# A change to a kernel

A Trainium2 kernel in Tile for eight cores. Each change is traced through the code before it is run; then its result is given, and at the end why.

## The inputs

From the reference program:

~~~python
kernel_name = 'mk_hybrid_d1_jaxref_r8_d49a73'
~~~

The reference program's inputs, by name, type and shape, before any split over the cores:

~~~text
L0_attn_a_x: bfloat16 [1, 1024, 256]
L0_attn_a_Wq: bfloat16 [256, 256]
L0_attn_a_bq: bfloat16 [256]
L0_attn_a_Bq: bfloat16 [16, 256]
L0_attn_a_Aq: bfloat16 [256, 16]
L0_attn_a_Wk: bfloat16 [256, 256]
L0_attn_a_bk: bfloat16 [256]
L0_attn_a_Bk: bfloat16 [16, 256]
L0_attn_a_Ak: bfloat16 [256, 16]
L0_attn_a_Wv: bfloat16 [256, 256]
L0_attn_a_bv: bfloat16 [256]
L0_attn_a_Bv: bfloat16 [16, 256]
L0_attn_a_Av: bfloat16 [256, 16]
L0_attn_a_Wo: bfloat16 [256, 256]
L0_attn_a_bo: bfloat16 [256]
L0_attn_a_Bo: bfloat16 [16, 256]
L0_attn_a_Ao: bfloat16 [256, 16]
L0_attn_b_Wqkv: bfloat16 [256, 16, 48]
L0_attn_b_bqkv: bfloat16 [16, 48]
L0_attn_b_Wout: bfloat16 [16, 16, 256]
L0_attn_b_bout: bfloat16 [256]
L0_ffn_w1: bfloat16 [1024, 256]
L0_ffn_b1: bfloat16 [1024]
L0_ffn_w2: bfloat16 [256, 1024]
L0_ffn_b2: bfloat16 [256]
~~~

## The kernel

This version passes the check below.

~~~python
from concourse import mybir
import concourse.bass as bass
from concourse.masks import make_identity
F32 = mybir.dt.float32
BF = mybir.dt.bfloat16
H16 = mybir.dt.float16
AF = mybir.ActivationFunctionType
ALU = mybir.AluOpType
AX = mybir.AxisListType
ET = mybir.EngineType
ALL = [list(range(8))]
C8 = ("core_a", "core_b", "hbm")
EXPSET = "natural_log_exp_and_others"
def input_shard_spec():
    spec = {f"L0_attn_a_W{n}": (C8, None) for n in "qkv"}
    spec |= {f"L0_attn_a_A{n}": (C8, None) for n in "qkv"}
    spec |= {f"L0_attn_a_b{n}": (C8,) for n in "qkv"}
    spec["L0_ffn_w1"] = (C8, None)
    spec["L0_ffn_w2"] = (None, C8)
    return spec
def kernel(tc, ins, outs):
    with tc.sbuf_pool(name="sb", bufs=1) as sb, tc.sbuf_pool(name="wk", bufs=2) as wk, tc.psum_pool(name="ps", bufs=1) as ps:
        body(tc, ins, outs, sb, wk, ps)
def body(tc, ins, outs, sb, wk, ps):
    nc = tc.nc
    out = outs[0]
    x = ins["L0_attn_a_x"][0]
    a = lambda k: ins["L0_attn_a_" + k]
    b = lambda k: ins["L0_attn_b_" + k]
    f = lambda k: ins["L0_ffn_" + k]
    S_ = lambda shape, dt=F32, nm="S": ps.tile(shape, dt, tag="S", bufs=2, name=nm)
    U_ = lambda shape, dt=F32, nm="U": ps.tile(shape, dt, tag="U", bufs=3, name=nm)
    V_ = lambda shape, dt=F32, nm="V": ps.tile(shape, dt, tag="V", bufs=1, name=nm)
    PE, ACT, DVE, POOL = nc.tensor, nc.scalar, nc.vector, nc.gpsimd
    xs = [sb.tile([128, k, 256], BF, name=f"x{c}") for c, k in enumerate((2, 2, 4))]
    xtile = lambda n: xs[min(n // 2, 2)][:, n % 2 if n < 4 else n - 4]
    astk = sb.tile([96, 48], BF, name="astk")
    wstk = sb.tile([96, 256], BF, name="wstk")
    bstk = sb.tile([48, 256], BF, name="bstk")
    bqk = sb.tile([128, 2], BF, name="bqk")
    bv1 = sb.tile([128, 32], BF, name="bv1")
    w1s = sb.tile([128, 256], BF, name="w1s")
    w2s = sb.tile([128, 2, 128], BF, name="w2s")
    wof = sb.tile([128, 2, 256], BF, name="wof")
    bof = sb.tile([128, 256], BF, name="bof")
    aos = sb.tile([128, 2, 16], BF, name="aos")
    b1r = sb.tile([128, 128], BF, name="b1r")
    br = sb.tile([128, 256], BF, name="br")
    bvr = sb.tile([128, 128], BF, name="bvr")
    wv = sb.tile([128, 2, 16, 16], BF, name="wv")
    wout = sb.tile([128, 2, 256], BF, name="wout")
    xo = sb.tile([128, 256], BF, name="xo")
    idb = sb.tile([128, 128], BF, name="idb")
    xv = x.rearrange("(p n) d -> p n d", n=8)
    sem = {k: tc.alloc_semaphore("ld_" + k) for k in ("w", "a", "b", "x0", "x1", "x2", "f", "o", "m")}
    sched = tc.manual_schedule(engines={ET.PE, ET.Activation, ET.DVE, ET.Pool})
    with sched:
        DVE.memset(astk[:], 0.0)
        warm = sb.tile([128, 512], H16, name="warm")
        DVE.memset(warm[:], 0.0)
        DVE.memset(b1r[:], 0.0)
        DVE.memset(br[:], 0.0)
        DVE.memset(bof[:], 0.0)
        DVE.memset(bvr[:], 0.0)
        DVE.memset(bqk[:], 0.0)
        for r in (32, 96):
            DVE.memset(bqk[r : r + 1, 1:2], 1.0)
        with tc.tile_critical(name="loads", done={
            (sem["w"], 96): [wstk, bstk], (sem["a"], 48): [astk], (sem["b"], 80): [bqk, bv1],
            (sem["x0"], 16): [xs[0]], (sem["x1"], 16): [xs[1]], (sem["x2"], 16): [xs[2]],
            (sem["f"], 32): [w1s, w2s], (sem["o"], 48): [wof, bof, aos],
            (sem["m"], 16 * 8): [b1r, br, bvr, wv, wout],
        }):
            sy = nc.sync
            def ldx(c):
                sy.dma_start(out=xs[c][:], in_=xv[:, 2 * c : 2 * c + (2, 2, 4)[c], :]).then_inc(sem[f"x{c}"], 16)
            for i, n in enumerate("qkv"):
                POOL.dma_start(out=astk[32 * i : 32 * i + 32, 16 * i : 16 * i + 16], in_=a("A" + n)[:, :]).then_inc(sem["a"], 16)
            for c in range(3):
                ldx(c)
            for i, n in enumerate("qkv"):
                sy.dma_start(out=wstk[32 * i : 32 * i + 32, :], in_=a("W" + n)[:, :]).then_inc(sem["w"], 16)
            for i, n in enumerate("qkv"):
                sy.dma_start(out=bstk[16 * i : 16 * i + 16, :], in_=a("B" + n)[:, :]).then_inc(sem["w"], 16)
            for i, v in enumerate((a("bq"), a("bk"))):
                for h in range(2):
                    sy.dma_start(out=bqk[64 * h : 64 * h + 16, i : i + 1], in_=v[16 * h : 16 * h + 16].unsqueeze(1)).then_inc(sem["b"], 16)
            sy.dma_start(out=bv1[:], in_=a("bv")[:].unsqueeze(0).broadcast_to([128, 32])).then_inc(sem["b"], 16)
            sy.dma_start(out=w1s[:], in_=f("w1")[:, :]).then_inc(sem["f"], 16)
            sy.dma_start(out=w2s[:], in_=f("w2").rearrange("(m p) f -> p m f", p=128)).then_inc(sem["f"], 16)
            sy.dma_start(out=wof[:], in_=a("Wo").rearrange("(m p) f -> p m f", p=128)).then_inc(sem["o"], 16)
            sy.dma_start(out=bof[0:16, :], in_=a("Bo")[:, :]).then_inc(sem["o"], 16)
            sy.dma_start(out=aos[:], in_=a("Ao").rearrange("(m p) f -> p m f", p=128)).then_inc(sem["o"], 16)
            for m in range(2):
                sy.dma_start(out=wv[:, m], in_=b("Wqkv")[128 * m : 128 * m + 128, :, 32:48]).then_inc(sem["m"], 16)
            sy.dma_start(out=wout[:], in_=b("Wout").rearrange("(m h) d o -> (h d) m o", m=2)).then_inc(sem["m"], 16)
            sy.dma_start(out=b1r[0:8, :], in_=f("b1")[:].rearrange("(r f) -> r f", r=8)).then_inc(sem["m"], 16)
            for i, v in enumerate((a("bo"), f("b2"), b("bout"))):
                sy.dma_start(out=br[i : i + 1, :], in_=v[:].unsqueeze(0)).then_inc(sem["m"], 16)
            sy.dma_start(out=bvr[0:16, 0:16], in_=b("bqkv")[:, 32:48]).then_inc(sem["m"], 16)
        make_identity(nc, idb[:])
        ACT.preload_act_table_set(EXPSET)
        wt = sb.tile([128, 2, 6, 64], H16, name="wt")
        DVE.memset(wt[:], 0.0)
        mxb = sb.tile([128, 9, 128], H16, name="mxb")
        DVE.memset(mxb[:], 0.0)
        va = sb.tile([128, 8, 34], H16, name="va")
        for col in (0, 33):
            DVE.memset(va[:, :, col : col + 1], 1.0)
        def busy(k, bank=U_, rows=128):
            dm = bank([128, 512], F32, "dm")
            for _ in range(k):
                PE.matmul(dm[:], warm[0:rows, 0:128], warm[0:rows, :], start=True, stop=True)
        busy(8)
        epsb = sb.tile([128, 1], F32, name="epsb")
        DVE.memset(epsb[:], 1e-5)
        neg1 = sb.tile([128, 2, 1], F32, name="neg1")
        DVE.memset(neg1[:], -1.0)
        mone = sb.tile([128, 1], H16, name="mone")
        DVE.memset(mone[:], -1.0)
        ones = sb.tile([128, 128], H16, name="ones")
        POOL.memset(ones[:], 1.0)
        cneg = sb.tile([128, 128], H16, name="cneg")
        POOL.memset(cneg[:], -1.0 / 256.0)
        onesf = sb.tile([128, 128], F32, name="onesf")
        POOL.memset(onesf[:], 1.0 / 262144.0)
        idh = sb.tile([128, 128], H16, name="idh")
        ACT.copy(idh[:], idb[:])
        idf = sb.tile([128, 128], F32, name="idf")
        ids = sb.tile([96, 96], BF, name="ids")
        ACT.copy(ids[:], idb[0:96, 0:96])
        ACT.mul(ids[0:32, :], idb[0:32, 0:96], 0.25)
        v0 = V_([128, 512], F32, "v0")
        at_ps, wt_ps, cm_ps = v0[0:48, 0:96], v0[:, 96:288].rearrange("p (m c) -> p m c", m=2), v0[:, 288:384]
        at = sb.tile([48, 96], H16, name="at")
        wtr = sb.tile([128, 2, 96], H16, name="wtr")
        def wt1():
            PE.matmul(at_ps, astk[:], ids[:], start=True, stop=True)
            ACT.mul(at[:], at_ps, 0.5)
        def wt2():
            for m in range(2):
                PE.matmul(wt_ps[:, m], wstk[:, 128 * m : 128 * m + 128], ids[:], start=True, stop=False)
                PE.matmul(wt_ps[:, m], bstk[:, 128 * m : 128 * m + 128], at[:], start=False, stop=True)
            ACT.copy(wtr[:], wt_ps)
        def wt3():
            for m in range(2):
                PE.matmul(cm_ps, cneg[:], wtr[:, m, :], start=(m == 0), stop=(m == 1))
            g6 = lambda ap: ap.rearrange("p m (g k) -> p m g k", k=16)
            DVE.tensor_tensor(wt[:, :, :, 0:16], g6(wtr[:]), g6(cm_ps.unsqueeze(1).broadcast_to([128, 2, 96])), ALU.add)
            POOL.tensor_scalar(bqf[:, 0:1], bqk[:, 0:1], 0.25, None, ALU.mult)
            POOL.tensor_copy(bqf[:, 1:2], bqk[:, 1:2])
        bqf = sb.tile([128, 2], F32, name="bqf")
        xT = sb.tile([128, 2, 8, 128], H16, name="xT")
        dg = sb.tile([128, 8, 128], H16, name="dg")
        QT = sb.tile([128, 8, 128], H16, name="QT")
        KT = sb.tile([128, 8, 128], H16, name="KT")
        QaT = sb.tile([128, 8, 128], H16, name="QaT")
        mv = sb.tile([128, 8, 2], F32, name="mv")
        rs = sb.tile([128, 8], F32, name="rs")
        lnv = sb.tile([128, 8], F32, name="lnv")
        def stats(c):
            sts = [wk.tile([128, 6], F32, name="st", tag="st", bufs=4) for _ in range(2)]
            for j in range(2):
                n = 2 * c + j
                DVE.bn_stats(sts[j][:], xtile(n))
            for j in range(2):
                DVE.bn_aggr(mv[:, 2 * c + j, :], sts[j][:])
        def rstd(h):
            sl = slice(4 * h, 4 * h + 4)
            ACT.activation(lnv[:, sl], mv[:, sl, 1], AF.Ln, bias=epsb[:])
            ACT.activation(rs[:, sl], lnv[:, sl], AF.Exp, scale=-0.5)
        def diag(n, act):
            if act:
                ACT.activation(dg[:, n, :], idh[:], AF.Copy, scale=rs[:, n : n + 1])
            else:
                DVE.tensor_scalar(dg[:, n, :], idh[:], rs[:, n : n + 1], None, ALU.mult)
        def xTp(c):
            xp = U_([128, 2, 2, 128], F32, "xp")
            for j in range(2):
                n = 2 * c + j
                for m in range(2):
                    PE.matmul(xp[:, m, j], xtile(n)[:, 128 * m : 128 * m + 128], dg[:, n, :], start=True, stop=True)
            return xp
        def xTe(c, xp):
            ACT.copy(xT[:, :, 2 * c : 2 * c + 2], xp[:])
        def proj(bank, i, lo, hi):
            pr = bank([128, hi - lo, 128], F32, "pr")
            for m in range(2):
                PE.matmul(pr[:], wt[:, m, 2 * i : 2 * i + 2], xT[:, m, lo:hi], start=(m == 0), stop=(m == 1))
            return pr
        def proje(pr, i, lo, hi, act):
            dst = (QT, KT)[i][:, lo:hi]
            if act:
                ACT.activation(dst, pr[:], AF.Identity, bias=bqf[:, i : i + 1])
            else:
                DVE.tensor_scalar(dst, pr[:], bqf[:, i : i + 1], None, ALU.add)
        def vproj():
            v_ps = V_([128, 8, 32], F32, "v_ps")
            for n in range(8):
                for m in range(2):
                    PE.matmul(v_ps[:, n], xT[:, m, n], wt[:, m, 4:6, 0:16], start=(m == 0), stop=(m == 1))
            yield
            vt = sb.tile([128, 8, 32], F32, name="vt")
            ACT.copy(vt[:], v_ps[:])
            POOL.tensor_add(va[:, :, 1:33], vt[:], bv1[:].unsqueeze(1).broadcast_to([128, 8, 32]))
            yield
        aoT = sb.tile([128, 256], BF, name="aoT")
        POOL.memset(aoT[:], 0.0)
        def w_wo1():
            ao_ps = V_([16, 2, 128], F32, "ao_ps")
            for m in range(2):
                PE.matmul(ao_ps[:, m], aos[:, m, :], idb[:], start=True, stop=True)
            return ao_ps
        def w_wo1e(ao_ps):
            DVE.tensor_scalar(aoT[0:16, :], ao_ps[:].rearrange("p a b -> p (a b)"), 0.5, None, ALU.mult)
        def w_wo2():
            wo_ps = S_([128, 2, 256], F32, "wo_ps")
            for i in range(2):
                PE.matmul(wo_ps[:, i, :], bof[:, 128 * i : 128 * i + 128], aoT[:], start=(i == 0), stop=False)
            for i in range(2):
                for m in range(2):
                    PE.matmul(wo_ps[:, i, 128 * m : 128 * m + 128], wof[:, m, 128 * i : 128 * i + 128], idb[:], start=False, stop=(i == 1 and m == 1))
            DVE.tensor_copy(wom[:], wo_ps[:])
        stats(0)
        stats(1)
        rstd(0)
        wt1()
        busy(1)
        diag(0, True)
        diag(1, True)
        wt2()
        busy(2)
        x0 = xTp(0)
        stats(2)
        stats(3)
        diag(2, False)
        diag(3, False)
        rstd(1)
        diag(4, False)
        diag(5, False)
        wt3()
        x1 = xTp(1)
        busy(2, V_)
        xTe(0, x0)
        xTe(1, x1)
        diag(6, False)
        diag(7, False)
        x2 = xTp(2)
        x3 = xTp(3)
        k0 = proj(S_, 1, 0, 4)
        proje(k0, 1, 0, 4, False)
        xTe(2, x2)
        k1 = proj(U_, 1, 4, 6)
        xTe(3, x3)
        q0 = proj(S_, 0, 0, 2)
        k2 = proj(U_, 1, 6, 8)
        ao_ps = w_wo1()
        proje(k1, 1, 4, 6, True)
        proje(q0, 0, 0, 2, False)
        w_wo1e(ao_ps)
        proje(k2, 1, 6, 8, True)
        pid = nc.scalar.partition_id()
        nc.scalar.dma_start(out=xo[:], in_=xv[:, bass.ds(pid, 1), :].rearrange("p o d -> p (o d)"))
        obuf = sb.tile([128, 8, 34], F32, name="obuf")
        on = sb.tile([128, 8, 2, 16], H16, name="on")
        pts = {}
        hd = lambda h: slice(64 * h, 64 * h + 64)
        def S(n, h):
            s = S_([128, 1024], F32, "s")
            for c in range(2):
                PE.matmul(s[:, 512 * c : 512 * c + 512], QT[hd(h), n, :], KT[hd(h), 4 * c : 4 * c + 4, :], start=True, stop=True)
                yield
            i = 8 + n if h and n == 0 else n
            DVE.tensor_reduce(mxb[:, i, 64 * h + 32 : 64 * h + 33], s[:], AX.X, ALU.max, negate=True)
            yield
        def tr(n, h=None, fill=0):
            qa = U_([128, 512], F32, "qa")
            for _ in range(fill):
                PE.matmul(qa[:], warm[:, 0:128], warm[:], start=True, stop=True)
            PE.matmul(qa[:, 0:128], idh[:], QT[:, n, :], start=True, stop=False)
            PE.matmul(qa[:, 0:128], mxb[:, 8 + n if h else n, :], idh[:], start=False, stop=True)
            rows = slice(0, 128) if h is None else hd(h)
            ACT.copy(QaT[rows, n, :], qa[rows, 0:128])
        def ST(n, u):
            h, c = UNITS[n][u]
            s2 = U_([128, 4, 128], F32, "s2")
            for k in range(4):
                PE.matmul(s2[:, k, :], KT[hd(h), 4 * c + k, :], QaT[hd(h), n, :], start=True, stop=True)
            pts[n, u] = s2
        H0, H1 = ((0, 0), (0, 1)), ((1, 0), (1, 1))
        UNITS = [H0 + H1] + [H1 + H0] * 7
        def both(*gens):
            for _ in zip(*gens):
                pass
        def EX(n, u):
            pt = wk.tile([128, 4, 128], H16, name="pt", tag="pt", bufs=14)
            ACT.activation(pt[:], pts[n, u][:], AF.Exp)
            pts[n, u] = pt
        last = {}
        def O_(n):
            return last[n] if n >= 6 else v1[:, n % 2, 0:34]
        def PV(n, us):
            for u in us:
                h, c = UNITS[n][u]
                for k in range(4):
                    PE.matmul(O_(n)[:, 17 * h : 17 * h + 17], pts[n, u][:, k, :], va[:, 4 * c + k, 17 * h : 17 * h + 17], start=(u == 0 and k == 0), stop=(u == 3 and k == 3))
        def fin(n):
            r = wk.tile([128, 2, 1], F32, name="r", tag="r")
            if n < 5:
                ACT.copy(obuf[:, n], O_(n))
                POOL.tensor_tensor(r[:], obuf[:, n, 0:34:33].unsqueeze(2), neg1[:], ALU.pow)
                POOL.tensor_mul(on[:, n], obuf[:, n, 1:33].rearrange("p (h d) -> p h d", h=2), r[:].broadcast_to([128, 2, 16]))
            else:
                DVE.reciprocal(r[:], O_(n)[:, 0:34:33].unsqueeze(2))
                DVE.tensor_mul(on[:, n], O_(n)[:, 1:33].rearrange("p (h d) -> p h d", h=2), r[:].broadcast_to([128, 2, 16]))
        ssum = sb.tile([128, 2], F32, name="ssum")
        ssall = sb.tile([128, 8, 2], F32, name="ssall")
        wom = sb.tile([128, 2, 256], H16, name="wom")
        tern = sb.tile([128, 2, 256], BF, name="tern")
        wmine = sb.tile([128, 2, 256], BF, name="wmine")
        wall = sb.tile([128, 8, 512], BF, name="wall")
        so = sb.tile([128, 256], H16, name="so")
        mB = sb.tile([128, 2, 256], H16, name="mB")
        bvT = sb.tile([16, 128], H16, name="bvT")
        wabs = sb.tile([128, 2, 256], BF, name="wabs")
        def w_abs():
            for i, w in ((0, w1s[:]), (1, w2s[:].rearrange("p a b -> p (a b)"))):
                POOL.tensor_scalar(wabs[:, i, :], w, 0.0, 2.0, ALU.max, ALU.mult)
        def w_sums():
            ss_ps = U_([128, 2], F32, "ss_ps")
            for i, w in ((0, w1s[:]), (1, w2s[:].rearrange("p a b -> p (a b)"))):
                for m in range(2):
                    sl = slice(128 * m, 128 * m + 128)
                    PE.matmul(ss_ps[:, i : i + 1], wabs[:, i, sl], ones[:, 0:1], start=(m == 0), stop=False)
                    PE.matmul(ss_ps[:, i : i + 1], w[:, sl], mone[:], start=False, stop=(m == 1))
            yield
            ACT.copy(ssum[:], ss_ps[:])
            with tc.collective(replica_groups=ALL, shared_outs=[ssall[:]], sems=1) as cc:
                (recv,) = cc.sems
                cc.remote_dma_broadcast_einops(ssall[:], ssum[:], remote_sem=recv, repeat="R p f -> S p R f")
                cc.wait_inc(recv, 16, acquire=[ssall[:]])
            yield
        def w_tern1():
            t_ps = U_([128, 16], F32, "t_ps")
            PE.matmul(t_ps[:], onesf[:], ssall[:].rearrange("p r t -> p (r t)"), start=True, stop=True)
            t8 = sb.tile([128, 8, 2], F32, name="t8")
            ACT.copy(t8[:].rearrange("p r t -> p (r t)"), t_ps[:])
            t4 = sb.tile([128, 4, 2], F32, name="t4")
            POOL.tensor_add(t4[:], t8[:, 0:4], t8[:, 4:8])
            t2 = sb.tile([128, 2, 2], F32, name="t2")
            POOL.tensor_add(t2[:], t4[:, 0:2], t4[:, 2:4])
            t1 = sb.tile([128, 2], F32, name="t1")
            POOL.tensor_add(t1[:], t2[:, 0], t2[:, 1])
            th = sb.tile([128, 2], F32, name="th")
            POOL.tensor_scalar(th[:], t1[:], 1e-8, 0.5, ALU.max, ALU.mult)
            nth = sb.tile([128, 2], F32, name="nth")
            POOL.tensor_scalar(nth[:], th[:], -1.0, None, ALU.mult)
            for i, w in ((0, w1s[:]), (1, w2s[:].rearrange("p a b -> p (a b)"))):
                g1 = wk.tile([128, 256], BF, name="g1", tag="g1")
                POOL.tensor_scalar(g1[:], w, th[:, i : i + 1], None, ALU.is_gt)
                g2 = wk.tile([128, 256], BF, name="g2", tag="g2")
                POOL.tensor_scalar(g2[:], w, nth[:, i : i + 1], None, ALU.is_lt)
                POOL.tensor_tensor(tern[:, i, :], g1[:], g2[:], ALU.subtract)
        def w_tern2():
            tp = S_([128, 2, 256], F32, "tp")
            for i in range(2):
                for m in range(2):
                    PE.matmul(tp[:, i, 128 * m : 128 * m + 128], tern[:, i, 128 * m : 128 * m + 128], idb[:], start=True, stop=True)
            DVE.tensor_copy(wmine[:], tp[:])
            with tc.collective(replica_groups=ALL, shared_outs=[wall[:]], sems=1) as cc:
                (recv,) = cc.sems
                cc.remote_dma_broadcast_einops(wall[:], wmine[:].rearrange("p a b -> p (a b)"), remote_sem=recv, repeat="R p f -> S p R f")
                cc.wait_inc(recv, 16, acquire=[wall[:]])
        sv = sb.tile([128, 2, 128], H16, name="sv")
        sel = sb.tile([128, 128], BF, name="sel")
        def w_sel():
            l4 = sb.tile([128, 4, 16], BF, name="l4")
            l2 = sb.tile([128, 2, 16], BF, name="l2")
            i8 = idb[:].rearrange("p (h d) -> p h d", d=16)
            POOL.tensor_add(l4[:], i8[:, 0:4], i8[:, 4:8])
            POOL.tensor_add(l2[:], l4[:, 0:2], l4[:, 2:4])
            POOL.memset(sel[:], 0.0)
            POOL.memset(sv[:], 0.0)
            POOL.tensor_add(sel[:, 0:16], l2[:, 0], l2[:, 1])
            POOL.tensor_copy(idf[:], idb[:])
        def w_b1():
            s8 = sb.tile([128, 2, 8, 16], F32, name="s8")
            s4 = sb.tile([128, 2, 4, 16], F32, name="s4")
            s2_ = sb.tile([128, 2, 2, 16], F32, name="s2_")
            POOL.tensor_add(s8[:], wv[:, :, 0:8], wv[:, :, 8:16])
            POOL.tensor_add(s4[:], s8[:, :, 0:4], s8[:, :, 4:8])
            POOL.tensor_add(s2_[:], s4[:, :, 0:2], s4[:, :, 2:4])
            POOL.tensor_add(sv[:, :, 0:16], s2_[:, :, 0], s2_[:, :, 1])
        svT = sb.tile([128, 384], H16, name="svT")
        def w_b2():
            so_ps = S_([128, 256], F32, "so_ps")
            for m in range(2):
                PE.matmul(so_ps[:], sel[:], wout[:, m, :], start=(m == 0), stop=(m == 1))
            DVE.tensor_copy(so[:], so_ps[:])
        def w_b3():
            bb = S_([128, 3, 128], F32, "bb")
            for m in range(2):
                PE.matmul(bb[:, m], sv[:, m], idh[:], start=True, stop=True)
            PE.matmul(bb[:, 2], bvr[:], ones[:], start=True, stop=True)
            DVE.tensor_copy(svT[:], bb[:].rearrange("p a b -> p (a b)"))
        def w_b4(m_ps):
            for m in range(2):
                PE.matmul(m_ps[:, m], svT[:, 128 * m : 128 * m + 128], so[:], start=True, stop=True)
            ACT.copy(mB[:], m_ps[:])
        def open_X(i):
            X = S_([128, 256], F32, "X")
            PE.matmul(X[:], idh[:, i : i + 1].broadcast_to([128, 128]), br[:], start=True, stop=False)
            return X
        def open_h():
            hp = [U_([128, 4, 128], F32, "hp") for _ in range(2)]
            for c in range(2):
                PE.matmul(hp[c][:], b1r[:], idh[:, 4 * c : 4 * c + 4].unsqueeze(2).broadcast_to([128, 4, 128]), start=True, stop=False)
            return hp
        w_sel()
        w_abs()
        both(S(0, 0), S(0, 1))
        q1 = proj(U_, 0, 2, 6)
        proje(q1, 0, 2, 6, True)
        q2 = proj(U_, 0, 6, 8)
        proje(q2, 0, 6, 8, True)
        ws = w_sums()
        next(ws)
        def unit(n, u):
            ST(n, u)
            EX(n, u)
        vp = vproj()
        next(vp)
        tr(0, 0)
        next(ws)
        next(vp)
        v1 = V_([128, 4, 128], F32, "v1")
        w_b1()
        both(S(1, 0))
        unit(0, 0)
        tr(0, 1, 1)
        s1 = S(1, 1)
        next(s1)
        unit(0, 1)
        next(s1), next(s1)
        unit(0, 2)
        s0 = S(2, 0)
        next(s0)
        ST(0, 3)
        next(s0), next(s0)
        EX(0, 3)
        w_tern1()
        tr(1, fill=1)
        both(S(2, 1))
        for n in range(1, 8):
            s0, s1 = (S(n + 2, 0), S(n + 2, 1)) if n < 6 else (iter(range(3)), iter(range(3)))
            unit(n, 0)
            next(s0)
            for _ in range(3 if n == 7 else 0):
                PE.matmul(v1[:, 2:4], warm[:, 0:128], warm[:, 0:256], start=True, stop=True)
            unit(n, 1)
            next(s0), next(s0)
            if n in (1, 2):
                tr(n + 1, fill=1)
            ST(n, 2)
            if n == 6:
                w_b2()
                tr(7)
                w_b3()
            EX(n, 2)
            if n == 7:
                PV(5, range(4))
                fin(5)
            next(s1)
            ST(n, 3)
            next(s1), next(s1)
            if 2 < n < 6:
                tr(n + 1)
            EX(n, 3)
            if n < 6:
                PV(n - 1, range(4))
                fin(n - 1)
            if n == 7:
                last[6] = S_([128, 34], F32, "o6")[:]
                PV(6, range(4))
                fin(6)
                last[7] = U_([128, 34], F32, "o7")[:]
            if n == 4:
                w_tern2()
        PV(7, range(4))
        fin(7)
        X = open_X(0)
        PE.matmul(X[:], idb[:], xo[:], start=False, stop=False)
        w_wo2()
        m_ps = U_([128, 2, 256], F32, "m_ps")
        w_b4(m_ps)
        OR = sb.tile([128, 8, 32], H16, name="OR")
        with tc.collective(replica_groups=ALL, shared_outs=[OR[:]], sems=1) as cc:
            (recv,) = cc.sems
            cc.remote_dma_broadcast_einops(OR[:], on[:].rearrange("p n h d -> p n (h d)"), remote_sem=recv, rearrange="R p S f -> S p R f")
            cc.wait_inc(recv, 16, acquire=[OR[:]])
        tpo = V_([128, 2, 128], H16, "tpo")
        ORf = OR[:].rearrange("p r c -> p (r c)")
        for m in range(2):
            PE.transpose(tpo[:, m], ORf[:, 128 * m : 128 * m + 128], idh[:])
        orT = sb.tile([128, 2, 128], H16, name="orT")
        DVE.tensor_copy(orT[:], tpo[:])
        for m in range(2):
            PE.matmul(X[:], orT[:, m], wom[:, m], start=False, stop=(m == 1))
        hp = open_h()
        def norm_T(X, i, opened=lambda Y: None, normed=lambda: None):
            Y = open_X(i)
            opened(Y)
            busy(2, V_)
            st = wk.tile([128, 6], F32, name="st2", tag="st2")
            DVE.bn_stats(st[:], X[:])
            m_ = wk.tile([128, 2], F32, name="mv2", tag="mv2")
            DVE.bn_aggr(m_[:], st[:])
            xf = wk.tile([128, 256], F32, name="xf", tag="xf")
            DVE.tensor_copy(xf[:], X[:])
            lv = wk.tile([128, 1], F32, name="lv", tag="lv")
            ACT.activation(lv[:], m_[:, 1:2], AF.Ln, bias=epsb[:])
            rr = wk.tile([128, 1], F32, name="rr", tag="rr")
            ACT.activation(rr[:], lv[:], AF.Exp, scale=-0.5)
            normed()
            PE.matmul(Y[:], idf[:], xf[:], start=False, stop=False)
            xn = wk.tile([128, 256], H16, name="xn", tag="xn")
            xt = wk.tile([128, 2, 128], H16, name="xt", tag="xt")
            tps = [V_([128, 128], H16, "tp0"), U_([128, 128], H16, "tp1")]
            for m in range(2):
                sl = slice(128 * m, 128 * m + 128)
                DVE.tensor_scalar(xn[:, sl], xf[:, sl], m_[:, 0:1], rr[:], ALU.subtract, ALU.mult)
                PE.transpose(tps[m][:], xn[:, sl], idh[:])
            for m in range(2):
                DVE.tensor_copy(xt[:, m], tps[m][:])
            return xt, Y
        def ffn(X, hp):
            xt, Y = norm_T(X, 1, normed=lambda: ACT.preload_act_table(AF.Gelu))
            g = wk.tile([128, 8, 128], H16, name="g", tag="g")
            for c in range(2):
                for m in range(2):
                    for k in range(4):
                        PE.matmul(hp[c][:, k, :], wall[:, 4 * c + k, 128 * m : 128 * m + 128], xt[:, m, :], start=False, stop=(m == 1 and k == 3))
            for c, p, q in ((0, 0, 2), (0, 2, 4), (1, 0, 2), (1, 2, 4)):
                ACT.activation(g[:, 4 * c + p : 4 * c + q, :], hp[c][:, p:q], AF.Gelu)
            for ft in range(8):
                PE.matmul(Y[:], g[:, ft, :], wall[:, ft, 256:512], start=False, stop=(ft == 7))
            return Y
        X = ffn(X, hp)
        ACT.preload_act_table_set(EXPSET)
        xt, Y = norm_T(X, 2, lambda Y: PE.matmul(Y[:], svT[:, 256:384], so[:], start=False, stop=False))
        for m in range(2):
            PE.matmul(Y[:], xt[:, m, :], mB[:, m, :], start=False, stop=(m == 1))
        hp = open_h()
        X = ffn(Y, hp)
        x4 = sb.tile([128, 256], BF, name="x4")
        DVE.tensor_copy(x4[:], X[:])
        every = sb.tile([128, 8, 256], BF, name="every")
        parts = [slice(32 * i, 32 * i + 32) for i in range(4)]
        with tc.collective(replica_groups=ALL, shared_outs=[every[p] for p in parts], sems=4) as cc:
            for p, recv in zip(parts, cc.sems):
                cc.remote_dma_broadcast_einops(every[p], x4[p, :], remote_sem=recv, repeat="R p f -> S p R f")
            for p, recv in zip(parts, cc.sems):
                cc.wait_inc(recv, 16, acquire=[every[p]])
        for i, p in enumerate(parts):
            (nc.sync, nc.scalar)[i % 2].dma_start(out=out[0].rearrange("(p n) d -> p n d", n=8)[p], in_=every[p])
~~~

## The check

Each version is built for the chip and then run in the instruction-level simulator with its race detector on. The run must end, and the outputs must be finite and agree with the reference within bounds. A version can fail by a data race, a semaphore race, a deadlock, NaN or inf, wrong values, a read of memory that it has not written, or a refusal by the build. The simulator fills memory that was never written with NaN and refuses most reads of bytes that still belong to an earlier tile. Tile gives a tile its slot at its first write; tiles of one tag take their slots in the order in which the code first writes them, while other ready work may be reordered; a deadlock over slots is found when the kernel is built.

## Change 1, to the kernel above

~~~diff
--- before.py
+++ after.py
@@ -235,16 +235,14 @@
         stats(3)
         diag(2, False)
         diag(3, False)
+        x1 = xTp(1)
+        busy(2, S_)
         rstd(1)
-        diag(4, False)
-        diag(5, False)
+        for n in range(4, 8):
+            diag(n, False)
         wt3()
-        x1 = xTp(1)
-        busy(2, V_)
         xTe(0, x0)
         xTe(1, x1)
-        diag(6, False)
-        diag(7, False)
         x2 = xTp(2)
         x3 = xTp(3)
         k0 = proj(S_, 1, 0, 4)
~~~

### Trace

1. The diff has one hunk.
 - `x1 = xTp(1)` moves from after `wt3()` to before `rstd(1)`. It touches tag U (3 slots), `dg[:, 2:4]`, `xs[1]` and `idh`.
 - `busy(2, V_)` becomes `busy(2, S_)` and moves up with it. Its `dm` leaves tag V (1 slot) for tag S (2 slots).
 - `diag(4..7, False)` becomes one loop before `wt3()`. Previously 4 and 5 came before it, while 6 and 7 followed `xTe(1, x1)`. It touches `dg[:, 4:8]`, `rs` and DVE order.
 - `xTe(0, x0)` and `xTe(1, x1)` now follow `wt3()` directly.

2. Does `xTp(1)` read anything not yet written? It reads tiles n=2,3: `xtile(2)` and `xtile(3)` lie in `xs[1]`, covered by `(sem["x1"], 16): [xs[1]]`. It also reads `dg[:, 2]` and `dg[:, 3]`, written by `diag(2, False)` and `diag(3, False)` on the two lines above. Those read `rs[:, 2:4]`, written by `rstd(0)` over columns 0..3. Every writer comes first in the code.

3. Do diags 4..7 have their scale? `rstd(1)` has `sl = slice(4, 8)` and reads `mv[:, 4:8, 1]`. `stats(2)` writes mv 4,5 and `stats(3)` writes 6,7, both earlier. The loop follows `rstd(1)`, so `rs[:, 4:8]` has its writer, and Tile supplies the ACT-to-DVE wait. `diag` on DVE writes H16 in SBUF with a [128,1] F32 scalar, an operand form already used for n=2.

4. Does the loop variable disturb a closure? `for n in range(4, 8)` binds `n` in `body`. `diag`, `S`, `tr`, `ST`, `EX`, `PV`, `fin` and the `xtile` lambda take `n` as a parameter; `stats`, `xTp` and `vproj` assign their own. No function reads the outer `n`.

5. Tag U, in write order: dm(8), dm(1), dm(2), x0, x1, x2, x3, k1, k2. The move leaves this order intact, since no U tile is first written between the old and new places of x1. With three slots: x0 follows dm(8), x1 follows dm(1), x2 follows dm(2), x3 needs x0 released by `xTe(0, x0)`, k1 needs x1 released by `xTe(1, x1)`, and k2 needs x2 released by `xTe(2, x2)`. Each release precedes its claimant in the code.

6. Tag V: v0, then formerly `dm`, then `ao_ps`. Now `ao_ps` comes straight after v0. The last reader of v0 is the DVE `tensor_tensor` on `cm_ps` in `wt3`, well before `w_wo1()`. The old `dm` had to wait for that reader; the new one does not touch V, so holding v0 open across `busy` blocks nothing.

7. Tag S: dm now goes first, then k0, q0, s(0,0), s(0,1). dm is [128,512] F32, 2048 bytes, one bank inside a two-bank slot sized by the [128,1024] scores, so PSUM stays at 4+3+1 = 8 banks. dm has no reader, and is finished when its two matmuls are. k0 takes the other slot; q0 takes dm's slot; s(0,0) needs k0 released by `proje(k0, ...)`, and s(0,1) needs q0 released by `proje(q0, ...)`, both earlier. A middle pair, such as s(2,0) after s(1,0), keeps the same distance of two. The last S tiles, o6, X, wo_ps and the later X, also keep their distances.

8. Could the fixed engine orders form a cycle?
 - PE: x0, x1, dm, cm, x2, x3, k0.
 - ACT: `wtr` copy, rstd(1), xTe(0), xTe(1).
 - DVE: stats 2 and 3, diags 2..7, wt's `tensor_tensor`.

 x1 waits on DVE diag 3, which needs rstd(0), already issued. rstd(1) waits on DVE stats, not on PE. cm waits on the ACT `wtr` copy, ahead of rstd(1). DVE's add waits on cm and on diag 7, which needs rstd(1). x2 waits on diag 5. Every edge points backward in the code, so no loop arises.

9. Do the dummy matmuls spoil an accumulation in S? The Trainium skill's PSUM page says `first_mm` clears the whole bank's written bits on its quadrants. Yet dm is alone in its slot, and q0's `proj` begins with `start=(m == 0)` over its full two-tile output. No open group shares that bank.

10. `wt` and `bqf`: `proj(S_, 1, 0, 4)` reads `wt`, and `proje(k0, ...)` reads `bqf`; both are written in `wt3`, still ahead. `xT` tiles 0..3 come from the two `xTe` calls, also ahead of k0.

11. Weighing: only order and one dummy bank changed, with no arithmetic altered. The riskiest new access is dm's claim on an S slot ahead of k0 and q0; it closes because dm has no reader beyond its own matmuls. The version is expected to pass.

Verdict before the run: it passes the check (chance of passing: 95 in 100).

### Result

The version passed the check.

## Why change 1 passed

A near version deadlocked:

~~~text
concourse.bass_interp.DeadlockException: Deadlock detected!
Tile dm_281 (needed by I-282, InstMatmult from kernel.py::113) is waiting for a slot of tag 'V' of pool 'ps' (bufs=1); all of that tag's slots are held by v0_215.
If the tiles on a line above must be live at the same time, raise bufs= for their tag or give some of them another tag.
Core 0, ins I-283, InstMatmult from kernel.py::113 deadlocked waiting for instruction I-282, InstMatmult from kernel.py::113 to start in instruction I-283
Core 0, ins I-290, InstMatmult from kernel.py::147 deadlocked waiting for instruction I-283, InstMatmult from kernel.py::113 to start in instruction I-290
[cut]
~~~

From that version to this one:

~~~diff
--- before.py
+++ after.py
@@ -237,5 +237,5 @@
         diag(3, False)
         x1 = xTp(1)
-        busy(2, V_)
+        busy(2, S_)
         rstd(1)
         for n in range(4, 8):
~~~

The risk is where the two dummy matmuls now stand: on the PE queue ahead of `wt3()`, whose `cm_ps` matmuls and DVE `tensor_tensor` are the last users of `v0`. Tag V has `bufs=1`, and `v0` holds that slot until those accesses are done. In the passing kernel `busy(2, V_)` came after `wt3()`, so `v0` could be released first.

The line that keeps this version right is `busy(2, S_)`. Tag S has `bufs=2`, and nothing of tag S is written before it, so dm gets a free slot at once. dm has no reader, and `q0`, which needs that slot back, is first written only after `k0`.

The near version differs only in `busy(2, V_)`. Its message says dm_281 waits for tag 'V' with "all of that tag's slots are held by v0_215". Under `manual_schedule` the PE order is that of the code: I-282 waits for the slot, I-283 behind it, and I-290 (from line 147, the first `cm_ps` matmul in `wt3`) behind that. `v0` cannot be released until `wt3` runs, so the cycle closes. The rule, from the code and the message: a tile's claim on a one-slot tag must not precede, on an in-order engine, the last use of the slot's holder.

The trace in hindsight. The forecast was right. Steps 6 and 7 decided it: 6 saw that the old `dm` had to wait for the last reader of `v0` and that "the new one does not touch V"; 7 found tag S free, with dm first and `q0` taking its slot. Step 8's edges all point backward, since dm has no slot to wait for. The counts hold: 4+3+1 = 8 banks, and the U order x0, x1, x2, x3, k1, k2 after three dm tiles is unchanged. Step 6 did not say outright that V at the new place would deadlock; the near run shows it. Step 1 is wrong in one detail: `xTp(1)` does not touch `idh`, since its matmuls read only `xtile(n)` and `dg`, and it is `diag` that reads `idh`; nothing turned on it. The result settles the slot doubts of steps 5 to 8 for the build and simulator; a chip was not run.

To carry over. When a filler matmul moves earlier on an in-order engine, check that the slot of its tag can be free by then: no use of the holder, and no work that such a use waits for, may sit later on the same queue.
